# A change to a kernel

A Trainium2 kernel in Tile for eight cores. Each change is traced through the code before it is run; then its result is given, and at the end why.

## The inputs

From the reference program:

~~~python
kernel_name = 'mk_adaln_d1_jaxref_r8_b2aa2c'
~~~

The reference program's inputs, by name, type and shape, before any split over the cores:

~~~text
L0_attn_x: bfloat16 [32, 256, 128]
L0_attn_W_qkv: bfloat16 [3072, 128]
L0_attn_b_qkv: bfloat16 [3072]
L0_attn_W_o: bfloat16 [128, 1024]
L0_attn_b_o: bfloat16 [128]
L0_ffn_gate_weight: bfloat16 [32, 128]
L0_ffn_gate_bias: bfloat16 [32]
L0_ffn_w_gate: bfloat16 [32, 128, 64]
L0_ffn_w_up: bfloat16 [32, 128, 64]
L0_ffn_w_down: bfloat16 [32, 64, 128]
L0_ffn_shared_w_gate: bfloat16 [128, 64]
L0_ffn_shared_w_up: bfloat16 [128, 64]
L0_ffn_shared_w_down: bfloat16 [64, 128]
L0_ffn_anchor_w_gate: bfloat16 [16, 128, 32]
L0_ffn_anchor_w_up: bfloat16 [16, 128, 32]
L0_ffn_anchor_w_down: bfloat16 [16, 32, 128]
L0_c: bfloat16 [32, 128]
L0_wmod: bfloat16 [128, 768]
~~~

## The kernel

This version passes the check below.

~~~python
from contextlib import ExitStack
from concourse import mybir
from concourse.kernels.custom_comms.mesh import tile_mesh_allgather_device
F32 = mybir.dt.float32
BF16 = mybir.dt.bfloat16
ACT = mybir.ActivationFunctionType
ALU = mybir.AluOpType
AX = mybir.AxisListType
NEG = -1.0e30
def input_shard_spec():
    ax = ("core_a", "core_b", "hbm")
    return {"L0_attn_x": (ax, None, None), "L0_c": (ax, None)}
def kernel(tc, ins, outs):
    nc = tc.nc
    x, out = ins["L0_attn_x"], outs[0]
    rg = [list(range(8))]
    V, A, G = nc.vector, nc.scalar, nc.gpsimd
    def mm(o, lhsT, rhs, start, stop):
        nc.tensor.matmul(o, lhsT=lhsT, rhs=rhs, start=start, stop=stop, skip_group_check=True)
    es = ExitStack()
    with es:
        cp = es.enter_context(tc.sbuf_pool(name="const", bufs=1))
        wk = es.enter_context(tc.sbuf_pool(name="work", bufs=2))
        pt = es.enter_context(tc.sbuf_pool(name="pt", bufs=4))
        def ct(shape, dt, name):
            return cp.tile(shape, dt, name=name)
        X = ct([128, 8, 128], BF16, "X")
        xv = x.rearrange("b (k p) d -> p (b k) d", p=128)
        nc.sync.dma_start(out=X[:, 0:4], in_=xv[:, 0:4])
        c4 = ct([4, 128], BF16, "c4")
        nc.scalar.dma_start(out=c4[:], in_=ins["L0_c"][:, :])
        wmod = ct([128, 768], BF16, "wmod")
        nc.scalar.dma_start(out=wmod[:], in_=ins["L0_wmod"][:, :])
        Wn = ct([128, 8, 384], BF16, "Wn")
        wsrc = ins["L0_attn_W_qkv"].rearrange("(j p c) D -> p j (c D)", p=128, c=3)
        nc.sync.dma_start(out=Wn[:, 0:4], in_=wsrc[:, 0:4])
        b8 = ct([8, 384], BF16, "b8")
        nc.scalar.dma_start(out=b8[:], in_=ins["L0_attn_b_qkv"].rearrange("(j e) -> j e", j=8))
        nc.scalar.dma_start(out=Wn[:, 4:8], in_=wsrc[:, 4:8])
        cwB = ct([128, 20, 1024], BF16, "cwB")
        brow = cwB[0:1, 0:3].rearrange("o a b -> o (a b)")
        nc.sync.dma_start(out=brow, in_=ins["L0_attn_b_qkv"].rearrange("(o e) -> o e", o=1))
        nc.sync.dma_start(out=X[:, 4:8], in_=xv[:, 4:8])
        Won = ct([128, 1024], BF16, "Won")
        nc.sync.dma_start(out=Won[:], in_=ins["L0_attn_W_o"][:, :])
        borow = ct([1, 128], BF16, "borow")
        nc.sync.dma_start(out=borow[:], in_=ins["L0_attn_b_o"].rearrange("(o e) -> o e", o=1))
        gwn = ct([32, 128], BF16, "gwn")
        nc.sync.dma_start(out=gwn[:], in_=ins["L0_ffn_gate_weight"][:, :])
        gb16 = ct([128, 32], BF16, "gb16")
        nc.sync.dma_start(
            out=gb16[:],
            in_=ins["L0_ffn_gate_bias"].rearrange("(o e) -> o e", o=1).to_broadcast([128, 32]),
        )
        A.preload_act_table_set("natural_log_exp_and_others")
        ident = ct([128, 128], BF16, "ident")
        G.memset(ident[:], 1.0)
        G.affine_select(
            out=ident[:], in_=ident[:], pattern=[[1, 128]], compare_op=ALU.is_equal,
            fill=0.0, base=0, channel_multiplier=-1,
        )
        ones = ct([128, 128], BF16, "ones")
        V.memset(ones[:], 1.0)
        eps1 = ct([128, 1], F32, "eps1")
        V.memset(eps1[:], 1e-5)
        eps2 = ct([128, 1], F32, "eps2")
        V.memset(eps2[:], 1.1920929e-07)
        mhalf = ct([128, 4], F32, "mhalf")
        V.memset(mhalf[:], -0.5)
        maskM = ct([128, 4, 128], BF16, "maskM")
        G.memset(maskM[:], 0.0)
        G.affine_select(
            out=maskM[:], in_=maskM[:], pattern=[[0, 4], [1, 128]], compare_op=ALU.is_ge,
            fill=NEG, base=0, channel_multiplier=-1,
        )
        WqT = ct([128, 8, 128], BF16, "WqT")
        WkT = ct([128, 8, 128], BF16, "WkT")
        WvT = ct([128, 8, 128], BF16, "WvT")
        wvf = WvT[:].rearrange("p a b -> p (a b)")
        WoTb = ct([128, 4, 8, 128], BF16, "WoTb")
        bcol = ct([128, 3, 8], F32, "bcol")
        bv = ct([1, 1024], BF16, "bv")
        mod = ct([128, 6, 4], F32, "mod")
        gaB = ct([128, 4, 128], F32, "gaB")
        bob = ct([1, 4, 128], BF16, "bob")
        dgb = ct([128, 4, 128], BF16, "dgb")
        gwT = ct([128, 32], BF16, "gwT")
        nT = ct([128, 1024], BF16, "nT")
        qes = ExitStack()
        qkp = qes.enter_context(tc.sbuf_pool(name="qkp", bufs=1))
        qT = qkp.tile([128, 8, 1024], BF16, name="qT")
        kT = qkp.tile([128, 8, 1024], BF16, name="kT")
        X1 = ct([128, 8, 128], F32, "X1")
        h2T = ct([128, 1024], BF16, "h2T")
        cwT = ct([48, 1024], BF16, "cwT")
        outS = ct([128, 8, 128], BF16, "outS")
        cwd = nc.dram_tensor("cwd", [48, 1024], BF16)
        wg = ct([128, 42 * 64], BF16, "wg")
        wu = ct([128, 42 * 64], BF16, "wu")
        wd = ct([128, 21, 128], BF16, "wd")
        mps = es.enter_context(tc.psum_pool(name="mps", bufs=2))
        def mtile(shape, dt, name="m"):
            return mps.tile(shape, dt, name=name, tag="m")
        def rsqrt_act(o, i, scale, eps):
            A.activation(o, i, ACT.Ln, bias=eps, scale=scale)
            A.activation(o, o, ACT.Exp, scale=-0.5)
        scT = ct([128, 2, 4], BF16, "scT")
        scB = ct([128, 2, 4, 128], BF16, "scB")
        def modulation():
            sg = wk.tile([4, 128], F32, name="sg")
            A.activation(sg[:], c4[:], ACT.Exp, scale=-1.0)
            V.tensor_scalar(sg[:], sg[:], 1.0, None, ALU.add)
            V.reciprocal(sg[:], sg[:])
            scf = wk.tile([4, 128], F32, name="scf")
            V.tensor_tensor(scf[:], sg[:], c4[:], ALU.mult)
            sc4 = wk.tile([4, 2, 128], BF16, name="sc4")
            V.tensor_copy(sc4[:, 0], scf[:])
            V.tensor_tensor(sc4[:, 1], scf[:], sc4[:, 0], ALU.subtract)
            scps = mtile([128, 2, 4], BF16)
            for v in range(2):
                nc.tensor.transpose(scps[:, v], sc4[:, v], ident[0:4, 0:4])
            V.tensor_copy(scT[:], scps[:])
            mp = mtile([128, 6, 4], F32)
            for j in range(6):
                for v in range(2):
                    mm(mp[:, j], wmod[:, j * 128:(j + 1) * 128], scT[:, v], j == 0 and v == 0, v == 1)
            V.tensor_copy(mod[:], mp[:])
            V.tensor_scalar(mod[:, 1], mod[:, 1], 1.0, None, ALU.add)
            V.tensor_scalar(mod[:, 4], mod[:, 4], 1.0, None, ALU.add)
        def clamp(o, i, tmp):
            V.tensor_scalar(tmp, i, 0.0, 2.0, ALU.is_ge, ALU.mult)
            V.tensor_scalar(tmp, tmp, -1.0, None, ALU.add)
            V.tensor_tensor(o, i, tmp, ALU.mult)
            V.scalar_tensor_tensor(o, o, 0.25, tmp, ALU.max, ALU.mult)
        def gates():
            for v in range(2):
                G.tensor_copy(scB[:, v], scT[:, v].unsqueeze(2).to_broadcast([128, 4, 128]))
            gps = mtile([128, 4, 128], F32)
            for b in range(4):
                for v in range(2):
                    mm(gps[:, b], scB[:, v, b], wmod[:, 256:384], b == 0 and v == 0, v == 1)
            tg = ct([128, 4, 128], F32, "tg")
            clamp(gaB[:], gps[:], tg[:])
        def gates2():
            tg2 = wk.tile([128, 4], F32, name="tg2")
            gbc = wk.tile([128, 4], F32, name="gbc")
            clamp(gbc[:], mod[:, 5], tg2[:])
            for b in range(4):
                G.tensor_scalar(dgb[:, b], ident[:], gbc[:, b:b + 1], 1.0, ALU.mult, ALU.mult)
        def wo_prep():
            tp = mtile([128, 8, 128], BF16)
            for j in range(8):
                nc.tensor.transpose(tp[:, j], Won[:, j * 128:(j + 1) * 128], ident[:])
            woT = ct([128, 8, 128], BF16, "woT")
            A.copy(woT[:], tp[:])
            for b in range(4):
                G.tensor_tensor(WoTb[:, b], woT[:],
                                gaB[:, b].unsqueeze(1).to_broadcast([128, 8, 128]), ALU.mult)
                G.tensor_tensor(bob[:, b], borow[:], gaB[0:1, b], ALU.mult)
            tp = mtile([128, 32], BF16)
            nc.tensor.transpose(tp[:], gwn[:], ident[0:32, 0:32])
            V.tensor_copy(gwT[:], tp[:])
        def ln1(hb):
            src = X[:, 4 * hb:4 * hb + 4]
            st = wk.tile([128, 4, 6], F32, name="st")
            mv = wk.tile([128, 4, 2], F32, name="mv")
            for k in range(4):
                V.bn_stats(st[:, k], src[:, k])
                V.bn_aggr(mv[:, k], st[:, k])
            rs = wk.tile([128, 4], F32, name="rs")
            rsqrt_act(rs[:], mv[:, :, 1], 1.0, eps1[:])
            xh = wk.tile([128, 4, 128], BF16, name="xh")
            for k in range(4):
                V.tensor_scalar(xh[:, k], src[:, k], mv[:, k, 0:1], rs[:, k:k + 1],
                                ALU.subtract, ALU.mult)
            yield
            tp = mtile([128, 4, 128], BF16)
            for k in range(4):
                nc.tensor.transpose(tp[:, k], xh[:, k], ident[:])
            hT = wk.tile([128, 512], BF16, name="hT")
            hq = wk.tile([128, 512], BF16, name="hq")
            tpf = tp[:].rearrange("p k t -> p (k t)")
            for i in range(2):
                b = 2 * hb + i
                c = slice(i * 256, i * 256 + 256)
                sa, ca = mod[:, 0, b:b + 1], mod[:, 1, b:b + 1]
                V.tensor_scalar(hT[:, c], tpf[:, c], ca, sa, ALU.mult, ALU.add)
                A.activation(hq[:, c], tpf[:, c], ACT.Square, bias=sa, scale=ca)
            yield
            sq = mtile([128, 512], F32)
            mm(sq[:], ones[:], hq[:], True, True)
            rr = wk.tile([128, 512], F32, name="rr")
            rsqrt_act(rr[:], sq[:], 1.0 / 128, eps2[:])
            V.tensor_tensor(nT[:, hb * 512:hb * 512 + 512], hT[:], rr[:], ALU.mult)
        def wqk_prep(c, W, eng):
            tp = mtile([128, 8, 128], BF16)
            for j in range(8):
                nc.tensor.transpose(tp[:, j], Wn[:, j, c * 128:(c + 1) * 128], ident[:])
            if eng is A:
                A.copy(W[:], tp[:])
            else:
                eng.tensor_copy(W[:], tp[:])
        def bias_prep():
            tp = mtile([128, 3, 8], BF16)
            b8v = b8[:].rearrange("j (p c) -> j c p", c=3)
            for c in range(3):
                nc.tensor.transpose(tp[:, c], b8v[:, c], ident[0:8, 0:8])
            V.tensor_copy(bcol[:], tp[:])
        def wv_prep():
            tp = mtile([128, 8, 128], BF16)
            for j in range(8):
                nc.tensor.transpose(tp[:, j], Wn[:, j, 256:384], ident[:])
            wv = wvf.rearrange("p (g par j d) -> p g par j d", g=2, par=2, j=4)
            tv = tp[:].rearrange("p a b -> p (a b)").rearrange(
                "p (g j par d) -> p g par j d", g=2, par=2, j=4)
            for g in range(2):
                V.tensor_copy(wv[:, g], tv[:, g])
            bsrc = brow.rearrange("o (g j par d c) -> o g c par j d", g=2, j=4, par=2, c=3)
            bdst = bv[:].rearrange("o (g par j d) -> o g par j d", g=2, par=2, j=4)
            for g in range(2):
                G.tensor_copy(bdst[:, g], bsrc[:, g, 2])
        def qk(hb, j, c, eng):
            tsl = slice(hb * 512, hb * 512 + 512)
            W, dst = ((WqT, qT), (WkT, kT))[c]
            ps = mtile([128, 512], F32)
            mm(ps[:], W[:, j], nT[:, tsl], True, True)
            if eng is A:
                A.activation(dst[:, j, tsl], ps[:], ACT.Identity, bias=bcol[:, c, j:j + 1])
            else:
                V.tensor_scalar(dst[:, j, tsl], ps[:], bcol[:, c, j:j + 1], None, ALU.add)
        units = [(b, g, par) for b in range(4) for g in range(2) for par in range(2)]
        st_ = {}
        def scores(u, sps):
            b, g, par = units[u]
            P = slice(par * 64, par * 64 + 64)
            t0 = b * 256
            sp = sps.tile([128, 3, 4, 128], F32, name="sp")
            for bank in (0, 2):
                mm(sp[:, bank], ident[:], maskM[:], True, False)
            for i in range(4):
                pr = 4 * g + i
                k0 = kT[P, pr, t0:t0 + 128]
                q0 = qT[P, pr, t0:t0 + 128]
                q1 = qT[P, pr, t0 + 128:t0 + 256]
                mm(sp[:, 0, i], k0, q0, False, True)
                mm(sp[:, 1, i], k0, q1, i == 0, True)
            for i in range(4):
                pr = 4 * g + i
                mm(sp[:, 2, i], kT[P, pr, t0 + 128:t0 + 256], qT[P, pr, t0 + 128:t0 + 256], False, True)
            st_[u] = dict(sp=sp)
        def maxes(u):
            d = st_[u]
            sp = d["sp"]
            nm = pt.tile([128, 8], F32, name="nm")
            V.tensor_reduce(nm[:, 0:4], sp[:, 0:2].rearrange("p a i q -> p i a q"), AX.XY, ALU.max,
                            negate=True)
            V.tensor_reduce(nm[:, 4:8], sp[:, 2], AX.X, ALU.max, negate=True)
            d["nm"] = nm
        def exps(u):
            d = st_[u]
            sp, nm = d["sp"], d["nm"]
            sm = pt.tile([128, 8], F32, name="sm")
            P0 = pt.tile([128, 4, 256], BF16, name="P0")
            P1 = pt.tile([128, 4, 128], BF16, name="P1")
            for i in range(4):
                A.activation(P0[:, i].rearrange("p (a q) -> p a q", a=2), sp[:, 0:2, i], ACT.Exp,
                             bias=nm[:, i:i + 1], accum_out=sm[:, i:i + 1])
            for i in range(4):
                A.activation(P1[:, i], sp[:, 2, i], ACT.Exp, bias=nm[:, 4 + i:5 + i],
                             accum_out=sm[:, 4 + i:5 + i])
            d.update(sm=sm, P0=P0, P1=P1)
        def values(u):
            b, g, par = units[u]
            vp = mtile([128, 2, 256], F32)
            vc = (2 * g + par) * 256
            t0 = b * 256
            mm(vp[:], ones[0:1, :], bv[:, vc:vc + 256].unsqueeze(1).to_broadcast([1, 2, 256]), True, False)
            for k in range(2):
                mm(vp[:, k], nT[:, t0 + k * 128:t0 + k * 128 + 128], wvf[:, vc:vc + 256], False, True)
            st_[u]["vp"] = vp
        def vscale(u):
            d = st_[u]
            r = pt.tile([128, 8], F32, name="r")
            V.reciprocal(r[:], d["sm"][:])
            Vs = pt.tile([128, 8, 64], BF16, name="Vs")
            V.tensor_tensor(Vs[:], d["vp"][:].rearrange("p k (i d) -> p (k i) d", d=64),
                            r[:].unsqueeze(2).to_broadcast([128, 8, 64]), ALU.mult)
            d["Vs"] = Vs
        zts = {}
        def zstep(u, ih):
            b, g, _ = units[u]
            if b not in zts:
                zts[b] = wk.tile([128, 8, 256], BF16, name="zT")
            zp = mtile([128, 2, 256], F32)
            for par, uu in ((0, u - 1), (1, u)):
                P = slice(par * 64, par * 64 + 64)
                d = st_[uu]
                for j in range(2):
                    i = 2 * ih + j
                    mm(zp[P, j], d["Vs"][:, i], d["P0"][:, i], j == 0, False)
                    mm(zp[P, j, 128:256], d["Vs"][:, 4 + i], d["P1"][:, i], False, True)
            j0 = 4 * g + 2 * ih
            V.tensor_copy(zts[b][:, j0:j0 + 2], zp[:])
        def outproj(b):
            zT = zts[b]
            yp = mtile([128, 2, 128], F32)
            for k in range(2):
                mm(yp[:, k], ident[:], X[:, 2 * b + k], k == 0, False)
                mm(yp[:, k], ones[0:1, :], bob[:, b], False, False)
                for j in range(8):
                    mm(yp[:, k], zT[:, j, k * 128:(k + 1) * 128], WoTb[:, b, j], False, j == 7)
            A.copy(X1[:, 2 * b:2 * b + 2], yp[:])
            yield
            src = X1[:, 2 * b:2 * b + 2]
            st = wk.tile([128, 2, 6], F32, name="st2")
            mv = wk.tile([128, 2, 2], F32, name="mv2")
            for k in range(2):
                V.bn_stats(st[:, k], src[:, k])
                V.bn_aggr(mv[:, k], st[:, k])
            rs = wk.tile([128, 2], F32, name="rs2")
            G.tensor_scalar(rs[:], mv[:, :, 1], 1e-5, 1.0, ALU.add, ALU.mult)
            G.tensor_tensor(rs[:], rs[:], mhalf[:, 0:2], ALU.pow)
            yield
            xh = wk.tile([128, 2, 128], BF16, name="xh2")
            for k in range(2):
                V.tensor_scalar(xh[:, k], src[:, k], mv[:, k, 0:1], rs[:, k:k + 1],
                                ALU.subtract, ALU.mult)
            tp = mtile([128, 2, 128], BF16)
            for k in range(2):
                nc.tensor.transpose(tp[:, k], xh[:, k], ident[:])
            V.tensor_scalar(h2T[:, b * 256:b * 256 + 256], tp[:].rearrange("p k t -> p (k t)"),
                            mod[:, 4, b:b + 1], mod[:, 3, b:b + 1], ALU.mult, ALU.add)
        def router(hb):
            t0 = hb * 512
            lp = mtile([128, 4, 32], F32)
            for k in range(4):
                mm(lp[:, k], h2T[:, t0 + k * 128:t0 + (k + 1) * 128], gwT[:], k == 0, True)
            s = wk.tile([128, 4, 32], F32, name="s")
            if hb == 0:
                A.activation(s[:], lp[:], ACT.Exp, scale=-1.0)
                V.tensor_scalar(s[:], s[:], 1.0, None, ALU.add)
                V.reciprocal(s[:], s[:])
            else:
                A.activation(s[:], lp[:], ACT.Tanh, scale=0.5)
                V.tensor_scalar(s[:], s[:], 0.5, 0.5, ALU.mult, ALU.add)
            yield
            scb = wk.tile([128, 4, 4, 8], F32, name="scb")
            scf = scb[:].rearrange("p k a b -> p k (a b)")
            V.tensor_tensor(scf, s[:], gb16[:].unsqueeze(1).to_broadcast([128, 4, 32]), ALU.add)
            m8 = wk.tile([128, 4, 4, 8], F32, name="m8")
            for k in range(4):
                for a in range(4):
                    V.max(m8[:, k, a], scb[:, k, a])
            gs = wk.tile([128, 4, 8], F32, name="gs")
            G.memset(gs[:], NEG)
            V.tensor_tensor(gs[:, :, 0:4], m8[:, :, :, 0], m8[:, :, :, 1], ALU.add)
            gm = wk.tile([128, 4, 8], F32, name="gm")
            for k in range(4):
                V.max(gm[:, k], gs[:, k])
            yield
            pen = wk.tile([128, 4, 4], F32, name="pen")
            V.tensor_tensor(pen[:], gs[:, :, 0:4], gm[:, :, 1:2].to_broadcast([128, 4, 4]), ALU.is_ge)
            V.tensor_scalar(pen[:], pen[:], -1.0, 1.0e30, ALU.add, ALU.mult)
            msk = wk.tile([128, 4, 4, 8], F32, name="msk")
            mskf = msk[:].rearrange("p k a b -> p k (a b)")
            V.tensor_tensor(
                msk[:].rearrange("p k a b -> p (k a) b"), scb[:].rearrange("p k a b -> p (k a) b"),
                pen[:].rearrange("p k a -> p (k a)").unsqueeze(2).to_broadcast([128, 16, 8]), ALU.add)
            t8 = wk.tile([128, 4, 8], F32, name="t8")
            for k in range(4):
                V.max(t8[:, k], mskf[:, k])
            w = wk.tile([128, 4, 32], F32, name="w")
            V.tensor_tensor(w[:], mskf, t8[:, :, 5:6].to_broadcast([128, 4, 32]), ALU.is_ge)
            V.tensor_tensor(w[:], w[:], s[:], ALU.mult)
            ws = wk.tile([128, 4], F32, name="ws")
            V.tensor_reduce(ws[:], w[:], AX.X, ALU.add)
            yield
            V.tensor_scalar(ws[:], ws[:], 1e-20, 5.0, ALU.add, ALU.mult)
            V.reciprocal(ws[:], ws[:])
            cw = wk.tile([128, 4, 48], BF16, name="cw")
            V.tensor_tensor(cw[:, :, 0:32], w[:], ws[:].unsqueeze(2).to_broadcast([128, 4, 32]), ALU.mult)
            oh = wk.tile([128, 4, 16, 2], F32, name="oh")
            V.tensor_tensor(oh[:].rearrange("p k a b -> p k (a b)"), mskf,
                            t8[:, :, 0:1].to_broadcast([128, 4, 32]), ALU.is_ge)
            oh2 = wk.tile([128, 4, 16], F32, name="oh2")
            V.tensor_tensor(oh2[:], oh[:, :, :, 0], oh[:, :, :, 1], ALU.max)
            V.tensor_scalar(cw[:, :, 32:48], oh2[:], 0.1, None, ALU.mult)
            tp = mtile([48, 4, 128], BF16)
            for k in range(4):
                nc.tensor.transpose(tp[:, k], cw[:, k], ident[:])
            hs = slice(t0, t0 + 512)
            V.tensor_copy(cwT[:, hs], tp[:].rearrange("p k t -> p (k t)"))
            nc.sync.dma_start(out=cwd[:, hs], in_=cwT[:, hs])
            ev = cwd[0:32, hs].rearrange("(m e) t -> e m t", e=2)
            for e in range(2):
                nc.sync.dma_start(out=cwB[e * 64:(e + 1) * 64, 0:16, hs],
                                  in_=ev[e].unsqueeze(0).to_broadcast([64, 16, 512]))
            av = cwd[32:48, hs].rearrange("(m e) t -> e m t", e=4)
            for e in range(4):
                nc.sync.dma_start(out=cwB[e * 32:(e + 1) * 32, 16:20, hs],
                                  in_=av[e].unsqueeze(0).to_broadcast([32, 4, 512]))
        def moe_weights():
            V.tensor_copy(wg[0:1, 0:1], nT[0:1, 0:1])
            V.tensor_copy(wu[0:1, 0:1], nT[0:1, 0:1])
            V.tensor_copy(wd[0:1, 0:16, 0:1], nT[0:1, 0:16].unsqueeze(2))
            for t, n in ((wg, "gate"), (wu, "up")):
                nc.sync.dma_start(out=t[:, 0:2048].rearrange("h (e i) -> h e i", i=64),
                                  in_=ins["L0_ffn_w_" + n].rearrange("e h i -> h e i"))
                nc.sync.dma_start(out=t[:, 2048:2560].rearrange("h (e i) -> h e i", i=32),
                                  in_=ins["L0_ffn_anchor_w_" + n].rearrange("e h i -> h e i"))
                nc.sync.dma_start(out=t[:, 2560:2624], in_=ins["L0_ffn_shared_w_" + n][:, :])
            nc.sync.dma_start(out=wd[:, 0:16],
                              in_=ins["L0_ffn_w_down"].rearrange("(m e) i h -> (e i) m h", e=2))
            nc.sync.dma_start(out=wd[:, 16:20],
                              in_=ins["L0_ffn_anchor_w_down"].rearrange("(m e) i h -> (e i) m h", e=4))
            nc.sync.dma_start(out=wd[0:64, 20], in_=ins["L0_ffn_shared_w_down"][:, :])
        modulation()
        for _ in ln1(0):
            pass
        wqk_prep(0, WqT, A)
        wqk_prep(1, WkT, V)
        bias_prep()
        for j in range(4):
            qk(0, j, 0, A)
            qk(0, j, 1, V)
        wv_prep()
        moe_weights()
        def call(f, *a):
            def run():
                f(*a)
                yield
            return run()
        fill = []
        for j in range(4, 8):
            fill += [call(qk, 0, j, 0, A), call(qk, 0, j, 1, A)]
        fill += [call(gates), call(wo_prep), ln1(1), call(gates2)]
        for j in range(8):
            fill += [call(qk, 1, j, 0, A), call(qk, 1, j, 1, A)]
        def step(n=1):
            while n and fill:
                try:
                    next(fill[0])
                    n -= 1
                except StopIteration:
                    fill.pop(0)
        with tc.psum_pool(name="sps", bufs=2) as sps:
            scores(0, sps)
            maxes(0)
            for u in range(16):
                if u:
                    vscale(u - 1)
                if u + 1 < 16:
                    scores(u + 1, sps)
                    maxes(u + 1)
                exps(u)
                if u and u % 2 == 0:
                    zstep(u - 1, 0)
                    zstep(u - 1, 1)
                    if u % 4 == 0:
                        b = u // 4 - 1
                        fill.insert(0, outproj(b))
                        if b == 1:
                            fill.insert(1, router(0))
                step({0: 8, 6: 5, 7: 8, 8: 2}.get(u, 3))
                values(u)
            step(1000)
            vscale(15)
        qes.close()
        lp = es.enter_context(tc.sbuf_pool(name="late", bufs=1, reuse_waits="tile"))
        tail = []
        def fin():
            zstep(15, 0)
            zstep(15, 1)
            yield
            yield from outproj(3)
            yield
            yield from router(1)
        fill.append(fin())
        with tc.psum_pool(name="gup", bufs=2, reuse_waits="tile") as gp:
            for c in range(2):
                hs = slice(c * 512, c * 512 + 512)
                if c == 1:
                    step(1000)
                op = gp.tile([128, 512], F32, name="op")
                order = [20] + list(range(20))
                pend = None
                for i, m in enumerate(order):
                    n = 64 if m == 20 else 128
                    g_ = gp.tile([128, 512], F32, name="g_")
                    u_ = gp.tile([128, 512], F32, name="u_")
                    mm(g_[0:n], wg[:, m * 128:m * 128 + n], h2T[:, hs], True, True)
                    mm(u_[0:n], wu[:, m * 128:m * 128 + n], h2T[:, hs], True, True)
                    if pend is not None:
                        mm(op[:], *pend, i == 1, False)
                    s_ = pt.tile([128, 512], BF16, name="s_")
                    A.activation(s_[0:n], g_[0:n], ACT.Silu)
                    a_ = pt.tile([128, 512], BF16, name="a_")
                    V.tensor_tensor(a_[0:n], u_[0:n], s_[0:n], ALU.mult)
                    if m < 20:
                        a2 = pt.tile([128, 512], BF16, name="a2")
                        eng = G if m % 2 else V
                        eng.tensor_tensor(a2[:], a_[:], cwB[:, m, hs], ALU.mult)
                        a_ = a2
                    pend = (wd[0:n, m], a_[0:n])
                    step(1)
                mm(op[:], *pend, False, True)
                fo = wk.tile([128, 512], BF16, name="fo")
                A.copy(fo[:], op[:])
                fp = gp.tile([128, 4, 128], F32, name="op")
                for t in range(4):
                    mm(fp[:, t], fo[:, t * 128:(t + 1) * 128], dgb[:, 2 * c + t // 2], t == 0, True)
                V.tensor_tensor(outS[:, 4 * c:4 * c + 4], fp[:], X1[:, 4 * c:4 * c + 4], ALU.add)
        every = lp.tile([128, 8, 1024], BF16, name="every")
        mine = outS[:].rearrange("p a b -> p (a b)")
        tile_mesh_allgather_device(tc, every[:], mine, "R p f -> S p R f", replica_groups=rg)
        for r in range(8):
            nc.sync.dma_start(
                out=out[4 * r:4 * r + 4].rearrange("b (k p) d -> p (b k) d", p=128),
                in_=every[:, r].rearrange("p (a d) -> p a d", d=128))
~~~

## The check

Each version is built for the chip and then run in the instruction-level simulator with its race detector on. The run must end, and the outputs must be finite and agree with the reference within bounds. A version can fail by a data race, a semaphore race, a deadlock, NaN or inf, wrong values, a read of memory that it has not written, or a refusal by the build. The simulator fills memory that was never written with NaN and refuses most reads of bytes that still belong to an earlier tile. Tile gives a tile its slot at its first write; tiles of one tag take their slots in the order in which the code first writes them, while other ready work may be reordered; a deadlock over slots is found when the kernel is built.

## Change 1, to the kernel above

~~~diff
--- before.py
+++ after.py
@@ -81,7 +81,7 @@
         bcol = ct([128, 3, 8], F32, "bcol")
         bv = ct([1, 1024], BF16, "bv")
         mod = ct([128, 6, 4], F32, "mod")
-        gaB = ct([128, 4, 128], F32, "gaB")
+        gaB = ct([128, 4, 128], BF16, "gaB")
         bob = ct([1, 4, 128], BF16, "bob")
         dgb = ct([128, 4, 128], BF16, "dgb")
         gwT = ct([128, 32], BF16, "gwT")
@@ -105,7 +105,6 @@
             A.activation(o, i, ACT.Ln, bias=eps, scale=scale)
             A.activation(o, o, ACT.Exp, scale=-0.5)
         scT = ct([128, 2, 4], BF16, "scT")
-        scB = ct([128, 2, 4, 128], BF16, "scB")
         def modulation():
             sg = wk.tile([4, 128], F32, name="sg")
             A.activation(sg[:], c4[:], ACT.Exp, scale=-1.0)
@@ -127,32 +126,30 @@
             V.tensor_copy(mod[:], mp[:])
             V.tensor_scalar(mod[:, 1], mod[:, 1], 1.0, None, ALU.add)
             V.tensor_scalar(mod[:, 4], mod[:, 4], 1.0, None, ALU.add)
-        def clamp(o, i, tmp):
-            V.tensor_scalar(tmp, i, 0.0, 2.0, ALU.is_ge, ALU.mult)
-            V.tensor_scalar(tmp, tmp, -1.0, None, ALU.add)
-            V.tensor_tensor(o, i, tmp, ALU.mult)
-            V.scalar_tensor_tensor(o, o, 0.25, tmp, ALU.max, ALU.mult)
         def gates():
-            for v in range(2):
-                G.tensor_copy(scB[:, v], scT[:, v].unsqueeze(2).to_broadcast([128, 4, 128]))
-            gps = mtile([128, 4, 128], F32)
+            gv = mod[:].rearrange("p (a c) b -> p a c b", a=2)[:, :, 2]
+            gc = ct([128, 2, 4], F32, "gc")
+            sgn = ct([128, 2, 4], F32, "sgn")
+            V.tensor_scalar(sgn[:], gv, 0.0, 2.0, ALU.is_ge, ALU.mult)
+            V.tensor_scalar(sgn[:], sgn[:], -1.0, None, ALU.add)
+            V.tensor_tensor(gc[:], gv, sgn[:], ALU.mult)
+            V.scalar_tensor_tensor(gc[:], gc[:], 0.25, sgn[:], ALU.max, ALU.mult)
+            dga = ct([128, 4, 128], BF16, "dga")
             for b in range(4):
-                for v in range(2):
-                    mm(gps[:, b], scB[:, v, b], wmod[:, 256:384], b == 0 and v == 0, v == 1)
-            tg = ct([128, 4, 128], F32, "tg")
-            clamp(gaB[:], gps[:], tg[:])
-        def gates2():
-            tg2 = wk.tile([128, 4], F32, name="tg2")
-            gbc = wk.tile([128, 4], F32, name="gbc")
-            clamp(gbc[:], mod[:, 5], tg2[:])
+                G.tensor_scalar(dga[:, b], ident[:], gc[:, 0, b:b + 1], 1.0, ALU.mult, ALU.mult)
+            yield
+            yield
+            gp = mtile([128, 4, 128], F32)
+            mm(gp[:], ones[:], dga[:], True, True)
+            A.copy(gaB[:], gp[:])
             for b in range(4):
-                G.tensor_scalar(dgb[:, b], ident[:], gbc[:, b:b + 1], 1.0, ALU.mult, ALU.mult)
-        def wo_prep():
+                G.tensor_scalar(dgb[:, b], ident[:], gc[:, 1, b:b + 1], 1.0, ALU.mult, ALU.mult)
             tp = mtile([128, 8, 128], BF16)
             for j in range(8):
                 nc.tensor.transpose(tp[:, j], Won[:, j * 128:(j + 1) * 128], ident[:])
             woT = ct([128, 8, 128], BF16, "woT")
             A.copy(woT[:], tp[:])
+            yield
             for b in range(4):
                 G.tensor_tensor(WoTb[:, b], woT[:],
                                 gaB[:, b].unsqueeze(1).to_broadcast([128, 8, 128]), ALU.mult)
@@ -161,6 +158,7 @@
             nc.tensor.transpose(tp[:], gwn[:], ident[0:32, 0:32])
             V.tensor_copy(gwT[:], tp[:])
         def ln1(hb):
+            late = hb == 1
             src = X[:, 4 * hb:4 * hb + 4]
             st = wk.tile([128, 4, 6], F32, name="st")
             mv = wk.tile([128, 4, 2], F32, name="mv")
@@ -171,9 +169,12 @@
             rsqrt_act(rs[:], mv[:, :, 1], 1.0, eps1[:])
             xh = wk.tile([128, 4, 128], BF16, name="xh")
             for k in range(4):
-                V.tensor_scalar(xh[:, k], src[:, k], mv[:, k, 0:1], rs[:, k:k + 1],
-                                ALU.subtract, ALU.mult)
-            yield
+                eng = G if late or k == 3 else V
+                eng.tensor_scalar(xh[:, k], src[:, k], mv[:, k, 0:1], rs[:, k:k + 1],
+                                  ALU.subtract, ALU.mult)
+            yield
+            if late:
+                yield
             tp = mtile([128, 4, 128], BF16)
             for k in range(4):
                 nc.tensor.transpose(tp[:, k], xh[:, k], ident[:])
@@ -191,7 +192,7 @@
             mm(sq[:], ones[:], hq[:], True, True)
             rr = wk.tile([128, 512], F32, name="rr")
             rsqrt_act(rr[:], sq[:], 1.0 / 128, eps2[:])
-            V.tensor_tensor(nT[:, hb * 512:hb * 512 + 512], hT[:], rr[:], ALU.mult)
+            (G if late else V).tensor_tensor(nT[:, hb * 512:hb * 512 + 512], hT[:], rr[:], ALU.mult)
         def wqk_prep(c, W, eng):
             tp = mtile([128, 8, 128], BF16)
             for j in range(8):
@@ -265,10 +266,12 @@
             for i in range(4):
                 A.activation(P0[:, i].rearrange("p (a q) -> p a q", a=2), sp[:, 0:2, i], ACT.Exp,
                              bias=nm[:, i:i + 1], accum_out=sm[:, i:i + 1])
+            yield
             for i in range(4):
                 A.activation(P1[:, i], sp[:, 2, i], ACT.Exp, bias=nm[:, 4 + i:5 + i],
                              accum_out=sm[:, 4 + i:5 + i])
             d.update(sm=sm, P0=P0, P1=P1)
+            yield
         def values(u):
             b, g, par = units[u]
             vp = mtile([128, 2, 256], F32)
@@ -287,7 +290,7 @@
                             r[:].unsqueeze(2).to_broadcast([128, 8, 64]), ALU.mult)
             d["Vs"] = Vs
         zts = {}
-        def zstep(u, ih):
+        def zstep(u, ih, eng):
             b, g, _ = units[u]
             if b not in zts:
                 zts[b] = wk.tile([128, 8, 256], BF16, name="zT")
@@ -300,7 +303,10 @@
                     mm(zp[P, j], d["Vs"][:, i], d["P0"][:, i], j == 0, False)
                     mm(zp[P, j, 128:256], d["Vs"][:, 4 + i], d["P1"][:, i], False, True)
             j0 = 4 * g + 2 * ih
-            V.tensor_copy(zts[b][:, j0:j0 + 2], zp[:])
+            if eng is A:
+                A.copy(zts[b][:, j0:j0 + 2], zp[:])
+            else:
+                V.tensor_copy(zts[b][:, j0:j0 + 2], zp[:])
         def outproj(b):
             zT = zts[b]
             yp = mtile([128, 2, 128], F32)
@@ -320,11 +326,11 @@
             rs = wk.tile([128, 2], F32, name="rs2")
             G.tensor_scalar(rs[:], mv[:, :, 1], 1e-5, 1.0, ALU.add, ALU.mult)
             G.tensor_tensor(rs[:], rs[:], mhalf[:, 0:2], ALU.pow)
-            yield
             xh = wk.tile([128, 2, 128], BF16, name="xh2")
             for k in range(2):
-                V.tensor_scalar(xh[:, k], src[:, k], mv[:, k, 0:1], rs[:, k:k + 1],
+                G.tensor_scalar(xh[:, k], src[:, k], mv[:, k, 0:1], rs[:, k:k + 1],
                                 ALU.subtract, ALU.mult)
+            yield
             tp = mtile([128, 2, 128], BF16)
             for k in range(2):
                 nc.tensor.transpose(tp[:, k], xh[:, k], ident[:])
@@ -385,6 +391,7 @@
             oh2 = wk.tile([128, 4, 16], F32, name="oh2")
             V.tensor_tensor(oh2[:], oh[:, :, :, 0], oh[:, :, :, 1], ALU.max)
             V.tensor_scalar(cw[:, :, 32:48], oh2[:], 0.1, None, ALU.mult)
+            yield
             tp = mtile([48, 4, 128], BF16)
             for k in range(4):
                 nc.tensor.transpose(tp[:, k], cw[:, k], ident[:])
@@ -425,91 +432,129 @@
             qk(0, j, 1, V)
         wv_prep()
         moe_weights()
-        def call(f, *a):
-            def run():
-                f(*a)
-                yield
-            return run()
-        fill = []
-        for j in range(4, 8):
-            fill += [call(qk, 0, j, 0, A), call(qk, 0, j, 1, A)]
-        fill += [call(gates), call(wo_prep), ln1(1), call(gates2)]
-        for j in range(8):
-            fill += [call(qk, 1, j, 0, A), call(qk, 1, j, 1, A)]
-        def step(n=1):
-            while n and fill:
-                try:
-                    next(fill[0])
-                    n -= 1
-                except StopIteration:
-                    fill.pop(0)
-        with tc.psum_pool(name="sps", bufs=2) as sps:
+        class Fill:
+            def __init__(self):
+                self.chains = []
+            def add(self, g):
+                self.chains.append(g)
+            def step(self):
+                for g in list(self.chains):
+                    try:
+                        next(g)
+                    except StopIteration:
+                        self.chains.remove(g)
+            def flush(self):
+                while self.chains:
+                    self.step()
+        fill = Fill()
+        qk1 = [(1, j, c) for j in range(8) for c in range(2)]
+        starts = {1: [gates], 2: [lambda: ln1(1)]}
+        nqk = {5: 6, 6: 6, 7: 4}
+        ET = mybir.EngineType
+        with tc.psum_pool(name="sps", bufs=2) as sps, tc.manual_schedule(
+                engines={ET.PE, ET.Activation, ET.DVE}):
             scores(0, sps)
             maxes(0)
             for u in range(16):
                 if u:
                     vscale(u - 1)
                 if u + 1 < 16:
+                    if u == 7:
+                        for _ in range(4):
+                            if qk1:
+                                qk(*qk1.pop(0), V)
                     scores(u + 1, sps)
                     maxes(u + 1)
-                exps(u)
+                e = exps(u)
+                next(e)
                 if u and u % 2 == 0:
-                    zstep(u - 1, 0)
-                    zstep(u - 1, 1)
-                    if u % 4 == 0:
-                        b = u // 4 - 1
-                        fill.insert(0, outproj(b))
-                        if b == 1:
-                            fill.insert(1, router(0))
-                step({0: 8, 6: 5, 7: 8, 8: 2}.get(u, 3))
+                    zstep(u - 1, 0, V if u < 8 else A)
+                    zstep(u - 1, 1, V)
+                if u == 0:
+                    for j in range(4, 8):
+                        qk(0, j, 0, A)
+                        qk(0, j, 1, V)
+                for k in range(min(nqk.get(u, 0), len(qk1))):
+                    qk(*qk1.pop(0), A if k % 3 else V)
+                next(e)
+                for g in starts.get(u, []):
+                    fill.add(g())
+                fill.step()
+                if u and u % 4 == 0:
+                    fill.add(outproj(u // 4 - 1))
+                if u == 11:
+                    fill.add(router(0))
                 values(u)
-            step(1000)
+            fill.flush()
             vscale(15)
         qes.close()
         lp = es.enter_context(tc.sbuf_pool(name="late", bufs=1, reuse_waits="tile"))
-        tail = []
         def fin():
-            zstep(15, 0)
-            zstep(15, 1)
+            zstep(15, 0, A)
+            zstep(15, 1, V)
             yield
             yield from outproj(3)
             yield
             yield from router(1)
-        fill.append(fin())
-        with tc.psum_pool(name="gup", bufs=2, reuse_waits="tile") as gp:
-            for c in range(2):
+        fill.add(fin())
+        with tc.psum_pool(name="gup", bufs=2, reuse_waits="tile") as gp, tc.manual_schedule(
+                engines={ET.PE, ET.Activation, ET.DVE}):
+            items = [(c, m) for c in range(2) for m in [20] + list(range(20))]
+            acc = {}
+            def front(i):
+                c, m = items[i]
                 hs = slice(c * 512, c * 512 + 512)
-                if c == 1:
-                    step(1000)
-                op = gp.tile([128, 512], F32, name="op")
-                order = [20] + list(range(20))
-                pend = None
-                for i, m in enumerate(order):
-                    n = 64 if m == 20 else 128
-                    g_ = gp.tile([128, 512], F32, name="g_")
-                    u_ = gp.tile([128, 512], F32, name="u_")
-                    mm(g_[0:n], wg[:, m * 128:m * 128 + n], h2T[:, hs], True, True)
-                    mm(u_[0:n], wu[:, m * 128:m * 128 + n], h2T[:, hs], True, True)
-                    if pend is not None:
-                        mm(op[:], *pend, i == 1, False)
-                    s_ = pt.tile([128, 512], BF16, name="s_")
-                    A.activation(s_[0:n], g_[0:n], ACT.Silu)
-                    a_ = pt.tile([128, 512], BF16, name="a_")
+                n = 64 if m == 20 else 128
+                g_ = gp.tile([128, 512], F32, name="g_")
+                u_ = gp.tile([128, 512], F32, name="u_")
+                mm(g_[0:n], wg[:, m * 128:m * 128 + n], h2T[:, hs], True, True)
+                mm(u_[0:n], wu[:, m * 128:m * 128 + n], h2T[:, hs], True, True)
+                s_ = pt.tile([128, 512], BF16, name="s_")
+                A.activation(s_[0:n], g_[0:n], ACT.Silu)
+                return g_, u_, s_, n
+            def mid(i, fr):
+                c, m = items[i]
+                hs = slice(c * 512, c * 512 + 512)
+                g_, u_, s_, n = fr
+                a_ = pt.tile([128, 512], BF16, name="a_")
+                if m % 3 == 1:
+                    us = pt.tile([128, 512], BF16, name="us")
+                    A.copy(us[0:n], u_[0:n])
+                    V.tensor_tensor(a_[0:n], us[0:n], s_[0:n], ALU.mult)
+                else:
                     V.tensor_tensor(a_[0:n], u_[0:n], s_[0:n], ALU.mult)
-                    if m < 20:
-                        a2 = pt.tile([128, 512], BF16, name="a2")
-                        eng = G if m % 2 else V
-                        eng.tensor_tensor(a2[:], a_[:], cwB[:, m, hs], ALU.mult)
-                        a_ = a2
-                    pend = (wd[0:n, m], a_[0:n])
-                    step(1)
-                mm(op[:], *pend, False, True)
-                fo = wk.tile([128, 512], BF16, name="fo")
-                A.copy(fo[:], op[:])
-                fp = gp.tile([128, 4, 128], F32, name="op")
-                for t in range(4):
-                    mm(fp[:, t], fo[:, t * 128:(t + 1) * 128], dgb[:, 2 * c + t // 2], t == 0, True)
-                V.tensor_tensor(outS[:, 4 * c:4 * c + 4], fp[:], X1[:, 4 * c:4 * c + 4], ALU.add)
+                if m < 20:
+                    a2 = pt.tile([128, 512], BF16, name="a2")
+                    eng = G if m % 5 in (0, 2, 4) else V
+                    eng.tensor_tensor(a2[:], a_[:], cwB[:, m, hs], ALU.mult)
+                    a_ = a2
+                return a_, n
+            def back(i, am):
+                c, m = items[i]
+                a_, n = am
+                if m == 20:
+                    acc[c] = gp.tile([128, 512], F32, name="op")
+                mm(acc[c][:], wd[0:n, m], a_[0:n], m == 20, m == 19)
+                if m == 19:
+                    fo = wk.tile([128, 512], BF16, name="fo")
+                    A.copy(fo[:], acc[c][:])
+                    fp = gp.tile([128, 4, 128], F32, name="op")
+                    for t in range(4):
+                        mm(fp[:, t], fo[:, t * 128:(t + 1) * 128], dgb[:, 2 * c + t // 2], t == 0, True)
+                    V.tensor_tensor(outS[:, 4 * c:4 * c + 4], fp[:], X1[:, 4 * c:4 * c + 4], ALU.add)
+            fr, am = {}, {}
+            N = len(items)
+            for i in range(N + 4):
+                if i == 20:
+                    fill.flush()
+                if i < N:
+                    fr[i] = front(i)
+                if 0 <= i - 1 < N:
+                    am[i - 1] = mid(i - 1, fr.pop(i - 1))
+                if i < 20:
+                    fill.step()
+                if 0 <= i - 4 < N:
+                    back(i - 4, am.pop(i - 4))
         every = lp.tile([128, 8, 1024], BF16, name="every")
         mine = outS[:].rearrange("p a b -> p (a b)")
         tile_mesh_allgather_device(tc, every[:], mine, "R p f -> S p R f", replica_groups=rg)
~~~

### Trace

1. The diff, hunk by hunk.
   - `gaB` becomes BF16. `scB` and `clamp` go.
   - `gates` becomes a generator with `gc`, `sgn`, `dga` and m-tag tiles. It absorbs `gates2` and `wo_prep`.
   - `ln1` gets `late`, some GpSimd operations and one more `yield`.
   - `exps` becomes a generator. `zstep` takes an engine. `outproj` moves a `yield` and puts `xh` on G. `router` gains a `yield`.
   - The `fill` list becomes class `Fill`, one `next` per chain per step, with tables `starts` and `nqk`. PE, Activation and DVE come under `tc.manual_schedule`.
   - The MoE loop becomes `front`/`mid`/`back` with a new `us` tag in `pt`.

2. Gates: is every operand written and legal? `mod[:].rearrange("p (a c) b -> p a c b", a=2)[:, :, 2]` picks rows 2 and 5, the two gate rows, which `modulation` wrote. `dga` is a diagonal, so `mm(gp[:], ones[:], dga[:], True, True)` puts each column's gate on all partitions. That output is 512 fp32, one bank. The G operations read `ident`, `gc`, `woT`, `borow` and `gaB`, all in SBUF, so the Trainium skill's PSUM rule for GpSimd is kept. The BF16 gates lose only rounding. `gates` runs at u = 1, 2, 3, 4, so `WoTb` and `bob` are written at u=4. `outproj(0)` is added after the step of u=4 and first runs at u=5. This closes.

3. Space, bytes per partition. Added: `us` 4 x 1024 and `dga` 1024, with `gc` and `sgn` 32 each before padding. Removed: `scB` 2048, `tg` 2048, half of `gaB` 1024, and two small work tiles. The net is about zero. PSUM is 2 m banks + 2 x 3 sps banks = 8, then 2 + 6 in the MoE part. No growth there.

4. `ln1(1)`: on which trip does it write the second half of `nT`? Its yields, in order, are one after `xh`, one from `if late: yield`, and one after the `hT`/`hq` loop. The fourth `next` runs `mm(sq[:], ...)`, `rsqrt_act` and `(G if late else V).tensor_tensor(nT[:, hb * 512:hb * 512 + 512], ...)`.
   `starts = {1: [gates], 2: [lambda: ln1(1)]}` adds the chain at u=2, just before `fill.step()`. `Fill.step` gives each chain one `next`. The count is therefore:
   - u=2: `xh`.
   - u=3: only the late yield.
   - u=4: transposes, `hT`, `hq`.
   - u=5: `sq`, `rr` and `nT[:, 512:1024]`.

5. Who reads `nT[:, 512:1024]` first? `qk1` holds `(1, j, c)` entries, and `qk` reads `nT[:, tsl]` with `tsl = slice(512, 1024)`. `nqk = {5: 6, 6: 6, 7: 4}` gives six calls at u=5.
   Within one trip the order is: `next(e)`, `zstep` on even u, the `for k in range(min(nqk.get(u, 0), len(qk1)))` loop, `next(e)`, additions from `starts`, `fill.step()`. So at u=5 the six `qk` calls are traced before the `fill.step()` that gives `ln1(1)` its fourth `next`.
   Those calls are (j=0,c=0), (0,1), (1,0), (1,1), (2,0) and (2,1). Their `mm(ps[:], W[:, j], nT[:, tsl], True, True)` reads bytes that no earlier line has written.

6. Could anything have filled that half before? `ln1(0)` writes columns 0 to 511. `moe_weights` only reads `nT`. `nT` is a const-pool tile with one slot, taken at the first-half write, and no other name covers its second half. In the earlier kernel `ln1(1)` stood in the list ahead of all `qk(1, ...)`, and `step` exhausted the front chain first. That ordering is lost here.

7. Could scheduling put the write first? Dependencies follow traced order, so the later write is a write-after-read against the six matmuls and must wait for them. PE is also under `manual_schedule`, and its order has those matmuls before the `sq` matmul that feeds `rr`, which feeds `nT`. The stale read happens on every schedule.
   It is not a data race, because the tracker orders the read before the write.

8. What do the bytes hold? Memory never written is filled with NaN, so the moving operand is NaN and `ps` becomes NaN in all 512 columns. The copies write NaN into `qT` and `kT` for j = 0, 1, 2, columns 512 to 1023. `scores(8, sps)` is called at u=7 with `units[8]` = (2, 0, 0), tokens from 512, pr 0 to 3, and reads them. NaN then goes through `maxes`, `exps`, `zstep` and `outproj(2)` into `X1` and `out`. No later call recomputes those entries, since each `qk1` item is popped once.

9. Does a slot deadlock come at build, before this? Tag m has two slots.
   - `vp` of `values(u)` is freed by `vscale(u)` at the start of trip u+1, with no m tile between, except at u=15, where `fill.flush()` precedes `vscale(15)`.
   - What is left then? `outproj(2)` is added at u=12 and runs at 13, 14 and 15, so it is finished. `router(0)` is added after the step of u=11 and yields at 12, 13, 14 and 15. Only its last part is left, with one `tp`. `vp` and `tp` fit two slots.
   - Other m tiles are freed before their next yield. `sp` has two slots, and `scores(u+1)` needs `exps(u-1)`, which was traced earlier.

10. MoE pipeline. `front(i)` needs `g_` of i-2, freed by its Silu, and `u_` of i-2, freed in `mid(i-2)` one trip before. `a2` of item i-1 needs the slot of item i-5, read by `back(i-5)` on the previous trip. `acc[1]` starts at i=25, after `fo` has read `acc[0]` at i=24. `if i == 20: fill.flush()` precedes `front(21)`, so `h2T` and `cwB` for c=1 are written by then. No cycle is visible.

11. Other moved reads. `router(0)` starts at u=12, after `outproj(1)` finished at u=11. `zstep(u - 1, ...)` uses `Vs` from `vscale(u-1)` earlier in the same trip. These close.

12. Weighing. The certain fault is the read of `nT[:, 512:1024]` by six `qk` calls at u=5, before the write at the end of that trip. It is a read of unwritten bytes, but within a tile that already owns its slot and with no earlier tile beneath it. By the stated fill it should therefore surface as NaN in the matmul result rather than as an ownership refusal. The forecast is NaN, with the unwritten-read label as the near alternative.

Verdict before the run: it produces NaN or inf (chance of passing: 3 in 100).

### Result

The version read memory that it had not written, or went out of bounds.

~~~text
concourse.bass_interp.WorkerFailure: Worker process crashed during simulation: 1 (exit code 1), 2 (exit code 1), 3 (exit code 1), 4 (exit code 1), 5 (exit code 1), 6 (exit code 1), 7 (exit code 1), 8 (exit code 1)
Worker 1 raised RuntimeError: Attempt to read data for sbuf tensor nT_153 (id: 33) accessed memory that's uninitialized
(The other workers' errors are in this exception's `raised`, and on stderr.)
~~~

## Trying a fix

Steps 4 and 5 found this: worker 1's uninitialized read of `nT_153` is the tile `nT`, whose columns 512 to 1023 six `qk` calls read at u=5, ahead of that trip's fourth `next` on `ln1(1)`. A repair can finish that chain by u=4; starting it at u=1 does so.

~~~diff
--- before.py
+++ after.py
@@ -449,5 +449,5 @@
         fill = Fill()
         qk1 = [(1, j, c) for j in range(8) for c in range(2)]
-        starts = {1: [gates], 2: [lambda: ln1(1)]}
+        starts = {1: [gates, lambda: ln1(1)]}
         nqk = {5: 6, 6: 6, 7: 4}
         ET = mybir.EngineType
~~~

`ln1(1)` now gets its four `next` calls at u=1, 2, 3 and 4, so the second half of `nT` is written before the first `qk(1, ...)` at u=5. It shares those trips with `gates`, but each m tile of either chain is consumed before the next needs its slot, so two slots suffice. No space is added. The remaining risk is rounding in the BF16 gates, which could move a router choice, or a later fault that the crash hid. Chance of passing: 88 in 100.

The patched version passed the check.

The run confirms that with `ln1(1)` started at u=1 the read is no longer refused and the outputs agree with the reference; the patched version was not run on a chip. The patch cures the fault and alters only the `starts` line of the change. It gives up the one-trip offset between `gates` and `ln1(1)`. Removing the `if late:` yield would also put the write at u=4.

## Why change 1 failed

The check's rule decides: a version can fail by a read of memory that it has not written, as it does here by the `qk` matmuls' read of `nT`. Before the change the single `fill` list ran `ln1(1)` to its end ahead of any `qk(1, ...)`; the separate tables `starts` and `nqk` state no such order. Dependencies follow traced order, so a chip would also read before the write and compute the queries and keys of j = 0, 1 and 2 for tokens 512 to 1023 from leftover bytes. Those would be wrong values (not run).

The trace in hindsight. The cause was right; the named outcome was not. Steps 4 and 5 decided it, and they hold.

Step 8's "`ps` becomes NaN in all 512 columns" did not happen in this run, nor did the NaN that the step carries on through `qT` and `kT` to `out`: the read of `nT` was refused before a value was produced. Step 12 expected the fault to "surface as NaN in the matmul result rather than as an ownership refusal". What came was a third thing, a refusal of an uninitialized read, which that step had kept as "the near alternative".

Steps 9 and 10 found no slot deadlock. The failing version did reach simulation, and the patched version passed with `ln1(1)` one trip earlier. Step 12 named no second fault, and the passing run shows none.

To carry over. When work is moved into generators advanced one `next` per trip, count the yields to the trip that performs the write, and compare its place within that trip with the first reader's.
